# A change to a kernel

A Trainium2 kernel in raw Bass for eight cores. Each change is traced through the code before it is run; then its result is given, and at the end why.

## The inputs

The reference program's inputs, by name, type and shape, before any split over the cores:

~~~text
L0_attn_x: float32 [2, 4096, 2048]
L0_attn_w_dq: float32 [2048, 128]
L0_attn_gamma_q: float32 [128]
L0_attn_w_uq: float32 [128, 2048]
L0_attn_w_dkv: float32 [2048, 192]
L0_attn_gamma_kv: float32 [128]
L0_attn_w_ukv: float32 [128, 1280]
L0_attn_w_o: float32 [4096, 2048]
L0_ffn_w_up: float32 [4096, 2048]
L0_ffn_w_down: float32 [2048, 4096]
~~~

## The kernel

This version passes the check below. Parts that the changes do not touch are left out, as marked.

~~~python
import contextlib
import numpy as np
import ml_dtypes
import concourse.bass as bass
import concourse.mybir as mybir
from concourse.bass_utils import run_bass_kernel_spmd
F32 = mybir.dt.float32
BF16 = mybir.dt.bfloat16
I32 = mybir.dt.int32
AF = mybir.ActivationFunctionType
ALU = mybir.AluOpType
AX = mybir.AxisListType
BFD = ml_dtypes.bfloat16
B, S, D = 2, 4096, 2048
H, NKV = 16, 4
# ... lines 16 to 19 left out
EPS = 1e-5
CSC = float(1.0 / np.sqrt(128.0))
P = 128
NCH = 8
OWN = 8
IFF = 2 * D
NPC = 64
class Counts:
    def __init__(self, at=None):
        self.known = at
        self.at = {}
        self.n = {}
    def up(self, sem, *name, by=1):
        self.n[sem] = self.n.get(sem, 0) + by
        if name:
            self.at[(sem,) + name] = self.n[sem]
    def __call__(self, sem, *name):
        if self.known is None:
            return 1
        return self.known[(sem,) + name]
    def now(self, sem):
        return self.n.get(sem, 0)
# ... lines 42 to 47 left out
def attention_pairs():
    pairs = []
    for i in range(OWN):
        for g in range(NKV):
# ... lines 52 to 54 left out
            for kt in range(0, 4 * i, 2):
                runs.append(([(kt, 0, 0, 512), (kt + 1, 0, 512, 512)], False))
            for r, (tiles, diag) in enumerate(runs):
                pairs.append(Pair(n, tiles, diag, r == 0, r == len(runs) - 1))
# ... lines 59 to 62 left out
SUM_AT = {}
for _k in range(48):
    _at = 20 + 16 * _k // 3
    while _at in SUM_AT or PAIRS[_at].diag:
        _at += 1
    SUM_AT[_at] = _k
STREAM = [("x", k) for k in range(32)]
# ... lines 70 to 80 stand in the diff
    LAND[_it] = 16 * _uses[_s]
RING_END = {s: [it for it in STREAM[:N5] if SLOT[it] == s][-1] for s in (3, 4)}
def build_program():
    first = Counts()
    _write(first)
    second = Counts(first.at)
    return _write(second)
def _write(c):
    nc = bass.Bass("TRN2", target_bir_lowering=False,
                   detect_race_conditions=False)
    def din(name, shape, dtype=F32):
        return nc.dram_tensor(name, list(shape), dtype,
                              kind="ExternalInput").ap()
    x_pc = din("x_pc", (32, P, D))
    x_own = din("x_own", (OWN * P, D))
# ... lines 96 to 101 left out
    w_pc = din("w_pc", (NPC, P, D))
# ... lines 103 to 106 left out
    ropeQ = din("ropeQ", (P, OWN * 64))
# ... lines 108 to 112 left out
    out_own = nc.dram_tensor("out_own", [OWN * P, D], F32,
                             kind="ExternalOutput").ap()
    x1_dram = nc.dram_tensor("x1_dram", [4 * P, D], F32,
                             kind="Internal").ap()
    top = contextlib.ExitStack()
    def sem(name):
        return top.enter_context(nc.semaphore(name))
    with top:
# ... lines 121 to 125 left out
        def at(name, cols, dtype, off, rows=P):
            return nc.alloc_sbuf_tensor_at(name, [rows, cols], dtype, offset=off)
        R_W = region(65536)
        R_Q = region(32768)
        R_Y = region(32768)
        R_R = region(24576)
        R_K = region(32768)
        R_I = region(16384)
        R_S = region(4096)
# ... lines 135 to 140 stand in the diff
        E = [at(f"e{i}", 1024, BF16, R_Y + 24576 + 2048 * i) for i in range(3)]
        wuvb = at("wuvb", 8 * CKV, BF16, R_Y + 24576 + 6144)
        o_ = R_W
        xT = [at(f"xT{i}", D, BF16, o_ + 4096 * i) for i in range(6)]
        wdkvb = at("wdkvb", 16 * 192, BF16, o_ + 24576)
        wdqb = at("wdqb", D, BF16, o_ + 30720)
        wuqb = at("wuqb", D, BF16, o_ + 34816)
        qtok = at("qtok", D, BF16, o_ + 38912)
        rkt = [at(f"rkt{i}", 512, F32, o_ + 43008 + 2048 * i) for i in range(2)]
        rqt = at("rqt", OWN * 64, F32, o_ + 47104)
# ... lines 151 to 166 left out
        ksq = at("ksq", D, BF16, R_I)
        qsq = at("qsq", D, BF16, R_I + 4096)
        wuqf = at("wuqf", D, F32, R_I + 8192)
        wuvf = at("wuvf", 8 * CKV, F32, R_S)
        Wp = [at(f"wp{h}", D, BF16, R_W + 4096 * h) for h in range(H)]
        wob = [at(f"wob{i}", D, BF16, R_I + 4096 * i) for i in range(4)]
        Ob = [at(f"ob{i}", 512, BF16, R_S + 1024 * i) for i in range(2)]
        dg = [at(f"dg{i}", 512, BF16, R_S + 2048 + 1024 * i) for i in range(2)]
        hb = [at(f"hb{q}", IFF, BF16, R_W + 8192 * q) for q in range(OWN)]
        y2 = [at(f"y2_{t}", D, F32, R_Y + 8192 * t) for t in range(4)]
        y2 += [at(f"y2_{t + 4}", D, F32, R_Q + 8192 * t) for t in range(4)]
        yt = [at(f"yt{i}", D, F32, R_K + 16384 + 8192 * i) for i in range(2)]
        y1 = y2[0:4] + [yt[t % 2] for t in range(4)]
        xqT = [at(f"xqT{t}", D, BF16, R_Q + 4096 * t) for t in range(OWN)]
        wq = [at(f"wq{i}", D, BF16, R_K + 4096 * i) for i in range(8)]
        ints = [at(f"ints{i}", D, I32, R_I + 8192 * i) for i in range(2)]
        rl = [at(f"rl{i}", 512, F32, R_S + 2048 * i) for i in range(2)]
        def small(name, cols, dtype=F32):
            nbytes = cols * (2 if dtype == BF16 else 4)
            return at(name, cols, dtype, region((nbytes + 31) // 32 * 32))
        iden = small("iden", P, BF16)
        onesb = small("onesb", P, BF16)
        onesf = small("onesf", P)
        maskb = small("maskb", 32, BF16)
        wsum = small("wsum", NPC)
        wt = small("wt", 4)
        bsA = small("bsA", 60)
        mvA = small("mvA", 20)
        km = small("km", 8)
        qm = small("qm", 8)
        kmx = small("kmx", 1)
        rt = small("rt", 8)
        ex = small("ex", 32)
# ... lines 200 to 206 stand in the diff
        mv1 = small("mv1", OWN * 2)
        bst = small("bst", OWN * 24)
        bst1 = bst
        assert end[0] <= nc.sbuf_usable_end, end[0] - nc.sbuf_usable_end
        ps = top.enter_context(nc.psum_tensor("ps", [P, 4096], F32))
        psb = ps.bitcast(BF16)
        def bank(b):
            return ps[:, b * 512:(b + 1) * 512]
        def bankb(b):
            return psb[:, b * 1024:(b + 1) * 1024]
# ... lines 217 to 223 stand in the diff
        out_stored = sem("out_stored")
        pe1, dve1, act1, pool1 = sem("pe_kv"), sem("dve_kv"), sem("act_kv"), sem("pool_kv")
        pe2, dve2, act2, pool2 = sem("pe_att"), sem("dve_att"), sem("act_att"), sem("pool_att")
        pe3, dve3, act3, pool3 = sem("pe_out"), sem("dve_out"), sem("act_out"), sem("pool_out")
        pe4_, dve4_, act4_, pool4_ = sem("ffn_pe"), sem("ffn_dve"), sem("ffn_act"), sem("ffn_pool")
        NCONST, NWTS = 12 * 16, 2 * 16
        def order(oc):
# ... lines 231 to 233 left out
            else:
                for half in range(2):
                    for q in range(OWN):
                        yield q, half
        T_AFTER_UP = {4: 0, 6: 1}
        T_AFTER_DOWN = {(0, 0): 2, (0, 1): 3, (2, 0): 4, (2, 1): 5, (4, 0): 6, (4, 1): 7}
        def consumed(e, item):
            kind, k = item
            if kind == "x":
                e.wait_ge(pool1, c("pool1", "x", k))
            elif kind == "wo":
                e.wait_ge(pool2, c("pool2", "wo", k))
            elif kind == "ws" and k < 48:
                e.wait_ge(dve2, c("dve2", "ws", k))
            elif kind == "ws":
                e.wait_ge(act3, c("act3", "ws", k))
            else:
                e.wait_ge(pool4_, c("pool", "wq", k))
        def landed(e, item):
            e.wait_ge(ring_landed[SLOT[item]], LAND[item])
        with nc.Block() as blk:
            @blk.sync
            def _(s):
                sources = {"x": x_pc, "wo": wo_pc, "ws": w_pc, "wf": w_pc}
                def piece(item):
                    if PRIOR[item]:
                        consumed(s, PRIOR[item])
                    s.dma_start(out=ring[SLOT[item]][:], in_=sources[item[0]][item[1]]
                                ).then_inc(ring_landed[SLOT[item]], 16)
                def residual(t):
                    s.dma_start(out=y1[t][:], in_=x_own[t * P:(t + 1) * P, :]).then_inc(xres_landed[t], 16)
                for item in STREAM[:N5]:
                    piece(item)
                consumed(s, RING_END[3])
# ... lines 268 to 302 stand in the diff
                s.wait_ge(out_stored, 16 * OWN)
            @blk.gpsimd
            def _(p):
                p.dma_start(out=wdkvb[:], in_=wdkv_t).then_inc(wts, 16)
                p.dma_start(out=wdqb[:], in_=wdq_t).then_inc(wts, 16)
                for n in range(32):
                    landed(p, ("x", n))
                    if n >= 4:
                        p.wait_ge(pe1, c("pe1", "x", n - 4))
                    src = ring[SLOT[("x", n)]]
# ... lines 313 to 320 left out
                for n in range(32):
# ... lines 322 to 324 left out
                    elif n == 0:
                        p.wait_ge(pe1, c("pe1", "qn", NCH - 1))
                    p.tensor_copy(wob[n % 4][:], ring[SLOT[("wo", n)]][:]).then_inc(pool2, 1)
                    c.up("pool2", "wo", n)
                def clip(n):
                    if n >= 8:
                        p.wait_ge(pe4_, c("pe", "w", n - 8))
                    elif n == 4:
                        p.wait_ge(dve3, c("dve3", "xint", 7))
                        p.wait_ge(spilled[2], 16)
                        p.wait_ge(spilled[3], 16)
                    p.wait_ge(dve4_, c("dve", "wint", n))
                    p.tensor_scalar(wq[n % 8][:], ringi[SLOT[("wf", n)]][:], 1.0, -1.0,
                                    op0=ALU.min, op1=ALU.max).then_inc(pool4_, 1)
                    c.up("pool", "wq", n)
                for t in range(OWN):
                    p.wait_ge(dve3, c("dve3", "xint", t))
                    p.wait_ge(pe3, c("pe3", "out", t, 3))
# ... lines 343 to 365 stand in the diff
                def main(r, k):
                    at0 = (r % 2) * 1024
                    if r == 0 and k == 0:
                        e.wait_ge(wts, NWTS)
                    if r >= 2 and k == 0:
                        e.wait_ge(dve1, c("dve1", "z", r - 2))
                    n = 4 * r + k
# ... lines 373 to 386 left out
                def turn(r):
# ... lines 388 to 393 left out
                    for j in range(4):
                        e.transpose(bankb(4)[:, j * P:(j + 1) * P], zt[:, (4 * r + j) * P:(4 * r + j + 1) * P], iden[:])
                        e.transpose(psb[64:128, 4 * 1024 + 512 + j * P:4 * 1024 + 512 + (j + 1) * P],
                                    krb[:, j * 64:(j + 1) * 64], iden[:])
                    e.transpose(bankb(7)[:, 0:P], cqb[:], iden[:]).then_inc(pe1, 1)
                    c.up("pe1", "T", r)
                def knope(r):
# ... lines 401 to 403 left out
                    e.matmul(bank(5), wukb[:, 0:128], zT[:], start=True, stop=True)
                    e.matmul(bank(6), wukb[:, 128:256], zT[:], start=True, stop=True).then_inc(pe1, 1)
                    c.up("pe1", "kn", r)
                def uq(r):
                    e.wait_ge(dve1, c("dve1", "cqT", r))
                    e.matmul(bank(7), cqT[:], wuqb[:, 1536:2048], start=True, stop=True)
                    e.wait_ge(act1, c("act1", "kn", r))
                    e.wait_ge(dve1, c("dve1", "kr", r))
                    for k in range(3):
                        i = e.matmul(bank(4 + k), cqT[:], wuqb[:, k * 512:(k + 1) * 512], start=True, stop=True)
                    i.then_inc(pe1, 1)
                    c.up("pe1", "uq", r)
                def knorm(r):
                    e.wait_ge(dve1, c("dve1", "qrope", r))
                    e.wait_ge(act1, c("act1", "ksq", r))
                    for g in range(NKV):
                        i = e.matmul(bank(7), selb[:, 3 - g:131 - g], ksq[:, g * 512:(g + 1) * 512], start=g == 0, stop=g == 3)
                    i.then_inc(pe1, 1)
                    c.up("pe1", "kn2", r)
                def qturn(r):
                    e.wait_ge(act1, c("act1", "uq", r, 2))
                    for h in range(H):
                        i = e.transpose(bankb(5 + h // 8)[:, h % 8 * P:(h % 8 + 1) * P], qtok[:, h * P:(h + 1) * P], iden[:])
                    i.then_inc(pe1, 1)
                    c.up("pe1", "qT", r)
                def qnorm(r):
                    e.wait_ge(act1, c("act1", "qsq", r))
                    for g in range(NKV):
                        i = e.matmul(bank(5), selb[:, 3 - g:131 - g], qsq[:, g * 512:(g + 1) * 512], start=g == 0, stop=g == 3)
# ... lines 433 to 451 left out
                e.matmul(bank(4)[:, 0:32], onesf[0:4, :], ex[0:4, :], start=True, stop=True).then_inc(pe1, 1)
# ... lines 453 to 493 left out
                def sums(n):
# ... lines 495 to 497 left out
                    for b in range(4):
                        i = e.matmul(bank(7)[:, b:b + 1], Ob[n % 2][0:1, b * P:(b + 1) * P], onesb[0:1, 0:1],
# ... lines 500 to 502 left out
                def spread(n):
                    e.wait_ge(dve2, c("dve2", "dg", n))
                    e.matmul(bank(7), onesb[:], dg[n % 2][:], start=True, stop=True).then_inc(pe2, 1)
# ... lines 506 to 526 left out
                def out(t, k):
                    if t:
                        e.wait_ge(dve3, c("dve3", "y", t - 1, k))
                    elif k == 0:
# ... lines 531 to 533 left out
                    for h in range(H):
                        i = e.matmul(bank(k), Q4[t][:, h * P:(h + 1) * P], Wp[h][:, k * 512:(k + 1) * 512],
# ... lines 536 to 538 left out
                def xturn(t):
                    e.wait_ge(pool3, c("pool3", "xq", t))
                    if t:
                        e.wait_ge(dve3, c("dve3", "xT", t - 1))
                        e.wait_ge(act3, c("act3", "xT", t - 1))
                    else:
                        e.wait_ge(dve3, c("dve3", "su"))
                    for half in range(2):
                        for b in range(8):
                            dc = half * 8 + b
                            i = e.transpose(bankb(6 + half)[:, b * P:(b + 1) * P], xqT[t][:, dc * P:(dc + 1) * P], iden[:])
                        i.then_inc(pe3, 1)
                        c.up("pe3", "xT", t, half)
                for t in range(OWN):
                    for k in range(4):
                        out(t, k)
                        if t == 0 and k == 0:
                            e.wait_ge(dve3, c("dve3", "wtu"))
                            e.matmul(bank(7)[:, 0:2], onesf[:], wt[:, 0:2], start=True, stop=True).then_inc(pe3, 1)
                            c.up("pe3", "su")
                        if k == 0 and t >= 2:
                            xturn(t - 2)
# ... lines 561 to 572 stand in the diff
                            e.wait_ge(act4_, c("act", "hT", q - 1, 3))
                        for b in range(8):
                            k = r * 8 + b
                            i = e.transpose(bankb(bnk)[:, b * P:(b + 1) * P], hb[q][:, k * P:(k + 1) * P], iden[:])
                        i.then_inc(pe4_, 1)
                        c.up("pe", "hT", q, r)
                def matmuls(q, act_of, chunk, start, stop, last, *name):
                    for k in range(16):
                        n = chunk * 4 + k // 4
                        if k % 4 == 0:
                            e.wait_ge(pool4_, c("pool", "wq", n))
                        i = e.matmul(bank(q), act_of(k), wq[n % 8][:, k % 4 * 512:(k % 4 + 1) * 512],
                                     start=start and k == 0, stop=stop and k == 15)
                        if last and k % 4 == 3 and k < 15:
                            i.then_inc(pe4_, 1)
                            c.up("pe", "w", n)
                    i.then_inc(pe4_, 1)
                    c.up("pe", *name)
                    if last:
# ... lines 592 to 598 stand in the diff
                        if q < 4:
                            e.wait_ge(dve3, c("dve3", "y", 7, q))
                        elif q == 6:
                            e.wait_ge(dve3, c("dve3", "xT", 7))
# ... lines 603 to 618 stand in the diff
                        if ic == 7 and q in T_AFTER_UP:
                            hturn(T_AFTER_UP[q])
                for oc in range(4):
                    for q, half in order(oc):
                        if half == 0 and oc:
                            e.wait_ge(dve4_, c("dve", "y", oc - 1, q))
                        elif half == 0:
                            e.wait_ge(act4_, c("act", "hT", q, 3))
                            e.wait_ge(dve4_, c("dve", "hT", q, 2))
                        matmuls(q, lambda k: hb[q][:, (half * 16 + k) * P:(half * 16 + k + 1) * P],
                                8 + oc * 2 + half, half == 0, half == 1, q == 7, "down", oc, q, half)
                        if oc == 0 and (q, half) in T_AFTER_DOWN:
                            hturn(T_AFTER_DOWN[(q, half)])
            @blk.vector
            def _(v):
# ... lines 634 to 636 left out
                def own1():
                    v.wait_ge(dve1, c.now("dve1"))
                v.wait_ge(consts, NCONST)
                done1(v.tensor_scalar(wukb[:], wukf[:], gkc[:], None, op0=ALU.mult))
                done1(v.tensor_scalar(wuqb[:], wuqf[:], gqc[:], None, op0=ALU.mult))
                w3 = ap3(wuvf, 0, [[1024, P], [P, 8], [1, P]])
                done1(v.tensor_tensor(w3, w3, ap3(gbc, 0, [[P, P], [0, 8], [1, P]]), op=ALU.mult))
# ... lines 644 to 646 left out
                done1(v.tensor_tensor(ap3(wuvb, 0, [[1024, P], [P, 8], [1, P]]), w3,
                                      ap3(gw0, 0, [[8, P], [1, 8], [0, P]]), op=ALU.subtract), "weights")
                def norm(r):
# ... lines 650 to 661 left out
                    done1(v.tensor_scalar(var, var, float(EPS), None, op0=ALU.add), "var", r)
                    rk = rkt[r % 2]
                    v.wait_ge(rk_landed[r % 2], 16 * (r // 2 + 1))
                    done1(v.tensor_tensor(ap3(kt1, 0, [[256, P], [128, 2], [64, 2], [1, 64]]),
                                          ap3(ps, at0 + P, [[4096, P], [512, 2], [192, 2], [1, 64]]),
                                          ap3(rk, 0, [[512, P], [128, 2], [64, 2], [1, 64]]), op=ALU.mult))
                    for odd in range(2):
                        done1(v.tensor_tensor(ap3(kt2, odd, [[256, P], [128, 2], [64, 2], [2, 32]]),
                                              ap3(ps, at0 + P + 1 - odd, [[4096, P], [512, 2], [192, 2], [2, 32]]),
                                              ap3(rk, 256 + odd, [[512, P], [128, 2], [64, 2], [2, 32]]), op=ALU.mult))
# ... lines 672 to 674 left out
                    done1(v.tensor_tensor(krb[:], kt1[:], kt2[:], op=ALU.add), "krope", r)
                    v.wait_ge(act1, c("act1", "rstd", r))
                    for k, o_ in enumerate(spots):
                        dst = zt[:, (4 * r + k) * P:(4 * r + k + 1) * P] if k < 4 else cqb[:]
                        done1(v.tensor_scalar(dst, ps[:, o_:o_ + P], mvA[:, 2 * k:2 * k + 1], mvA[:, 2 * k + 1:2 * k + 2],
                                              op0=ALU.subtract, op1=ALU.mult), *(("z", r) if k == 4 else ()))
# ... lines 681 to 749 left out
                def weigh(n):
# ... lines 751 to 754 left out
                    done2(v.reciprocal(r_, bank(7)[:, 0:4]))
                    v.wait_ge(dve2, c.now("dve2"))
                    if n >= 2:
                        v.wait_ge(pe2, c("pe2", "bc", n - 2))
                    done2(v.tensor_tensor(ap3(dg[n % 2], 0, [[512, P], [P, 4], [1, P]]),
                                          ap3(iden, 0, [[P, P], [0, 4], [1, P]]),
                                          ap3(rec, n % 2 * 4, [[8, P], [1, 4], [0, P]]), op=ALU.mult), "dg", n)
                def normed(n):
                    v.wait_ge(pe2, c("pe2", "bc", n))
                    v.wait_ge(dve2, c("dve2", "o", n))
                    done2(v.tensor_tensor(Q4[n // 4][:, n % 4 * 512:(n % 4 + 1) * 512], Ob[n % 2][:], bank(7), op=ALU.mult),
                          "ot", n)
                def wunit(u):
                    v.wait_ge(pe2, c("pe2", "wunit", u))
                    done2(v.tensor_copy(Wp[u // 4][:, u % 4 * 512:(u % 4 + 1) * 512], bank(6)), "wp", u)
                def wsums(k):
                    item = ("ws", k)
                    landed(v, item)
                    done2(v.tensor_reduce(wsum[:, k:k + 1], ring[SLOT[item]][:], axis=AX.X, op=ALU.add,
                                          apply_absolute_value=True), "ws", k)
# ... lines 775 to 790 left out
                def done3(ins, *name):
                    ins.then_inc(dve3, 1)
                    c.up("dve3", *name)
                def own3():
                    v.wait_ge(dve3, c.now("dve3"))
                def done(ins, *name):
                    ins.then_inc(dve4_, 1)
                    c.up("dve", *name)
                def scale(out, k, dn, own):
                    dn(v.tensor_scalar(sc[:, k:k + 1], out, float(EPS), None, op0=ALU.max))
                    own()
                    dn(v.reciprocal(sc[:, 16 + k:17 + k], sc[:, k:k + 1]))
                    own()
                def wint(n):
                    landed(v, ("wf", n))
                    s_ = SLOT[("wf", n)]
                    done(v.tensor_scalar(ringi[s_][:], ring[s_][:], (rsupv if n < 32 else rsdnv)[:], None, op0=ALU.mult),
                         "wint", n)
                def wmean(which, s, rs, dn, own, *name):
                    dn(v.tensor_scalar(s[:], bank(7)[:, 0:1], 1.0 / float(IFF * D), float(EPS), op0=ALU.mult, op1=ALU.max))
                    own()
                    dn(v.reciprocal(rs[:], s[:]), *name)
                    own()
                def xcopy(t):
                    v.wait_ge(pe3, c("pe3", "xT", t, 0))
# ... lines 816 to 821 stand in the diff
                    for k in range(4):
                        cols = y1[t][:, k * 512:(k + 1) * 512]
                        v.wait_ge(pe3, c("pe3", "out", t, k))
                        v.wait_ge(xres_landed[t], 16)
                        done3(v.tensor_tensor(cols, bank(k), cols, op=ALU.add), "y", t, k)
                        own3()
                        done3(v.bn_stats(bst1[:, t * 24 + k * 6:t * 24 + k * 6 + 6], cols))
                        if t == 0 and k == 1:
                            v.wait_ge(pe3, c("pe3", "su"))
                            wmean("su", supv, rsupv, done3, own3, "su")
                        if k == 1 and t >= 2:
                            xcopy(t - 2)
                    own3()
                    m_, r_ = mv1[:, 2 * t:2 * t + 1], mv1[:, 2 * t + 1:2 * t + 2]
                    done3(v.bn_aggr(mv1[:, 2 * t:2 * t + 2], bst1[:, t * 24:t * 24 + 24]))
                    own3()
                    done3(v.tensor_scalar(r_, r_, float(EPS), None, op0=ALU.add), "var", t)
                    v.wait_ge(act3, c("act3", "rstd", t))
                    done3(v.tensor_scalar(y1[t][:], y1[t][:], m_, r_, op0=ALU.subtract, op1=ALU.mult), "x1", t)
                    own3()
                    done3(v.tensor_reduce(sc[:, 32 + t:33 + t], y1[t][:], axis=AX.X, op=ALU.max, apply_absolute_value=True))
                    own3()
                    scale(sc[:, 32 + t:33 + t], t, done3, own3)
                    if t >= 2:
# ... lines 846 to 886 stand in the diff
                        v.wait_ge(res_landed[q - 4], 16)
                    cols = y2[q][:, oc * 512:(oc + 1) * 512]
# ... lines 889 to 915 stand in the diff
                            down(oc, q)
                        for n in wint_after.get((oc, q), ()):
                            wint(n)
                        if oc == 3:
                            own()
                            done(v.bn_aggr(mv[:, q * 2:q * 2 + 2], bst[:, q * 24:q * 24 + 24]))
                            own()
                            done(v.tensor_scalar(mv[:, q * 2 + 1:q * 2 + 2], mv[:, q * 2 + 1:q * 2 + 2], float(EPS), None,
                                                 op0=ALU.add), "mv", q)
                            v.wait_ge(act4_, c("act", "rstd", q))
                            own()
                            done(v.tensor_scalar(y2[q][:], y2[q][:], mv[:, q * 2:q * 2 + 1], mv[:, q * 2 + 1:q * 2 + 2],
                                                 op0=ALU.subtract, op1=ALU.mult), "out", q)
            @blk.scalar
            def _(a):
# ... lines 931 to 942 left out
                def rstd(r):
# ... lines 944 to 946 left out
                    a.wait_ge(act1, c.now("act1"))
                    done1(a.activation(var, var, AF.Exp, scale=-0.5), "rstd", r)
                def qcopy(r):
                    a.wait_ge(pe1, c("pe1", "qT", r))
                    done1(a.activation(Q4[r][:, 1024:2048], bankb(6), AF.Copy))
                    a.wait_ge(act1, c.now("act1"))
# ... lines 953 to 956 left out
                def keys(r):
                    a.wait_ge(pe1, c("pe1", "kn", r))
                    for odd in range(2):
                        done1(a.activation(ap3(Kf, r * D + odd * 512, [[NCH * D, 64], [1024, 2], [1, 512]]),
                                           ap3(ps, 5 * 512, [[4096, 64], [512, 2], [1, 512]], 64 * odd), AF.Copy),
                              *(("kn", r) if odd else ()))
                    a.wait_ge(act1, c.now("act1"))
# ... lines 964 to 967 left out
                def queries(r):
# ... lines 969 to 971 left out
                    for k in range(3):
                        done1(a.activation(ap3(qtok, 32 * k, [[D, P], [P, H], [1, 32]]),
                                           ap3(ps, (4 + k) * 512, [[4096, P], [32, H], [1, 32]]), AF.Copy), "uq", r, k)
# ... lines 975 to 988 left out
                a.wait_ge(act1, c.now("act1"))
                done1(a.activation(rt[0:4, :], rt[0:4, :], AF.Exp, scale=0.5), "root")
                a.wait_ge(dve1, c("dve1", "negB"))
                for k, p_ in enumerate(PAIRS):
# ... lines 993 to 996 left out
                    a.activation(E[k % 3][:, 0:p_.width], ps[:, at0:at0 + p_.width], AF.Exp, scale=CSC,
                                 bias=negB[:, p_.n:p_.n + 1]).then_inc(act2, 1)
                    c.up("act2", "exp", k)
                def done3(ins, *name):
                    ins.then_inc(act3, 1)
                    c.up("act3", *name)
                def wsums(k):
                    item = ("ws", k)
                    landed(a, item)
                    done3(a.activation(ring[SLOT[item]][:], ring[SLOT[item]][:], AF.Abs, accum_out=wsum[:, k:k + 1]), "ws", k)
# ... lines 1007 to 1013 stand in the diff
                    if t >= 2:
                        xcopy(t - 2)
                    r_ = mv1[:, 2 * t + 1:2 * t + 2]
                    a.wait_ge(dve3, c("dve3", "var", t))
                    done3(a.activation(r_, r_, AF.Ln))
                    a.wait_ge(act3, c.now("act3"))
                    done3(a.activation(r_, r_, AF.Exp, scale=-0.5), "rstd", t)
                    for k in rest.get(t, ()):
                        wsums(k)
# ... lines 1023 to 1030 stand in the diff
                def relu(ic, q):
                    k = ic * OWN + q
# ... lines 1033 to 1052 stand in the diff
                    done(a.activation(var, var, AF.Ln))
                    a.wait_ge(act4_, c.now("act"))
                    done(a.activation(var, var, AF.Exp, scale=-0.5), "rstd", q)
    return nc
def _own_rows(cc):
    return (512 * np.arange(OWN)[:, None] + 4 * np.arange(P)[None, :] + cc).reshape(-1)
def _host_inputs(inputs, core):
# ... lines 1060 to 1066 left out
    up = np.asarray(inputs["L0_ffn_w_up"], np.float32)
# ... lines 1068 to 1075 left out
    own = _own_rows(cc)
    cols = np.concatenate([96 * np.arange(H)[:, None] + 32 * k + np.arange(32)[None, :] for k in range(3)]
# ... lines 1078 to 1094 left out
    tq = np.stack([Cq[own], Sq[own]]).reshape(2, OWN, P, QR).transpose(2, 1, 0, 3).reshape(P, OWN * 64)
# ... lines 1096 to 1099 left out
    return {
        "x_pc": x_pc,
        "x_own": np.ascontiguousarray(xs[own]),
        "wdq_t": np.ascontiguousarray(w_dq.reshape(16, P, CQ).transpose(1, 0, 2).reshape(P, 16 * CQ)),
        "wdkv_t": np.ascontiguousarray(w_dkv.reshape(16, P, CKV + KR).transpose(1, 0, 2).reshape(P, 16 * (CKV + KR))),
        "wuq_p": np.ascontiguousarray(w_uq[:, cols]),
# ... lines 1106 to 1129 left out
~~~

## The check

Each version is built for the chip and then run in the instruction-level simulator with its race detector on. The run must end, and the outputs must be finite and agree with the reference within bounds. A version can fail by a data race, a semaphore race, a deadlock, NaN or inf, wrong values, a read of memory that it has not written, or a refusal by the build. The simulator fills memory that was never written with NaN and refuses most reads of bytes that still belong to an earlier tile.

## Change 1, to the kernel above

~~~diff
--- before.py
+++ after.py
@@ -70,11 +70,22 @@
 for k in range(16):
     STREAM += [("wo", 2 * k), ("ws", 3 * k), ("wo", 2 * k + 1), ("ws", 3 * k + 1), ("ws", 3 * k + 2)]
 N5 = len(STREAM)
-STREAM += [("ws", k) for k in range(48, 64)] + [("wf", k) for k in range(NPC)]
+for k in range(48, 64):
+    STREAM.append(("ws", k))
+    if k in (53, 56, 59, 62):
+        STREAM.append(("wf", (k - 53) // 3))
+STREAM += [("wf", k) for k in range(4, NPC)]
+N3 = STREAM.index(("wf", 7))
 SLOT, LAND, PRIOR = {}, {}, {}
-_uses, _user = [0] * 5, [None] * 5
+_uses, _user = [0] * 7, [None] * 7
+_last3 = [(p - N5) % 3 for p in range(N3 - 3, N3)]
 for _p, _it in enumerate(STREAM):
-    _s = _p % 5 if _p < N5 else (_p - N5) % 3
+    if _p < N5:
+        _s = _p % 5
+    elif _p < N3:
+        _s = (_p - N5) % 3
+    else:
+        _s = ([5, 6] + _last3)[(_p - N3) % 5]
     SLOT[_it], PRIOR[_it] = _s, _user[_s]
     _uses[_s] += 1
     _user[_s] = _it
@@ -135,6 +146,7 @@
         Q4 = [at(f"q4_{i}", D, BF16, R_Q + 4096 * i) for i in range(OWN)]
         ring = [at(f"ring{i}", D, F32, R_R + 8192 * i) for i in range(3)]
         ring += [at(f"ring{i + 3}", D, F32, R_Y + 8192 * i) for i in range(2)]
+        ring += [at(f"ring{i + 5}", D, F32, R_I + 8192 * i) for i in range(2)]
         ringi = [r.bitcast(I32) for r in ring]
         Kf = at("kf", NCH * D, BF16, R_K)
         zt = at("zt", S, BF16, R_Y + 16384)
@@ -200,7 +212,8 @@
         negB = small("negB", 32)
         rec = small("rec", 8)
         supv, rsupv, sdnv, rsdnv = small("supv", 1), small("rsupv", 1), small("sdnv", 1), small("rsdnv", 1)
-        srow1, srow2 = small("srow1", OWN), small("srow2", OWN)
+        sq1, sq127, srow2 = small("sq1", OWN), small("sq127", OWN), small("srow2", OWN)
+        up128, dn128 = small("up128", 1), small("dn128", 1)
         hm = small("hm", OWN * 8)
         sc = small("sc", 48)
         mv = small("mv", OWN * 2)
@@ -217,7 +230,7 @@
         consts = sem("consts_landed")
         wts = sem("weights_landed")
         rk_landed = [sem(f"rk_landed{i}") for i in range(2)]
-        ring_landed = [sem(f"ring_landed{i}") for i in range(5)]
+        ring_landed = [sem(f"ring_landed{i}") for i in range(7)]
         xres_landed = [sem(f"xres_landed{t}") for t in range(OWN)]
         spilled = [sem(f"x1_spilled{t}") for t in range(4)]
         res_landed = [sem(f"res_landed{t}") for t in range(4)]
@@ -268,35 +281,22 @@
                 consumed(s, RING_END[4])
                 residual(0)
                 residual(1)
-                for k in (48, 49):
-                    piece(("ws", k))
+                for item in STREAM[N5:N5 + 2]:
+                    piece(item)
                 s.wait_ge(pe2, c("pe2", "pv", len(PAIRS) - 1))
                 s.wait_ge(pe2, c("pe2", "wunit", 63))
                 residual(2)
                 residual(3)
-                for k in range(50, 54):
-                    piece(("ws", k))
+                for item in STREAM[N5 + 2:N5 + 6]:
+                    piece(item)
                 residual(4)
                 residual(5)
-                for k in range(54, 64):
-                    piece(("ws", k))
-                piece(("wf", 0))
-                piece(("wf", 1))
-                s.wait_ge(dve3, c("dve3", "xint", 4))
-                s.wait_ge(spilled[0], 16)
-                residual(6)
-                piece(("wf", 2))
-                s.wait_ge(dve3, c("dve3", "xint", 5))
-                s.wait_ge(spilled[1], 16)
-                residual(7)
-                for k in range(3, 39):
-                    piece(("wf", k))
-                s.wait_ge(pe4_, c("pe", "up", 7, 7))
-                for t in range(4):
-                    s.wait_ge(spilled[t], 16)
-                    s.dma_start(out=y2[4 + t][:], in_=x1_dram[t * P:(t + 1) * P, :]).then_inc(res_landed[t], 16)
-                for k in range(39, NPC):
-                    piece(("wf", k))
+                for item in STREAM[N5 + 6:]:
+                    if item == ("wf", 7):
+                        s.wait_ge(pool3, c("pool3", "xq", 6))
+                    elif item == ("wf", 8):
+                        s.wait_ge(pool3, c("pool3", "xq", 7))
+                    piece(item)
                 for t in range(OWN):
                     s.wait_ge(dve4_, c("dve", "out", t))
                     s.dma_start(out=out_own[t * P:(t + 1) * P, :], in_=y2[t][:]).then_inc(out_stored, 16)
@@ -343,23 +343,13 @@
                     p.tensor_scalar(xqT[t][:], ints[t % 2][:], 127.0, -127.0,
                                     op0=ALU.min, op1=ALU.max).then_inc(pool3, 1)
                     c.up("pool3", "xq", t)
-                    for n in {5: (0, 1), 6: (2,), 7: (3,)}.get(t, ()):
+                    for n in {2: (0,), 3: (1,), 4: (2,), 5: (3,)}.get(t, ()):
                         clip(n)
-                for n in range(4, 32):
-                    clip(n)
-                def hround(q):
-                    for half in range(2):
-                        p.wait_ge(dve4_, c("dve", "hint", q, half))
-                        p.tensor_scalar(hb[q][:, half * D:(half + 1) * D], ints[half][:], 127.0, -127.0,
-                                        op0=ALU.min, op1=ALU.max).then_inc(pool4_, 1)
-                        c.up("pool", "h", q, half)
-                for n in range(32, 35):
-                    clip(n)
-                for q in range(OWN):
-                    hround(q)
-                    for n in {0: (35,), 4: (36, 37, 38, 39)}.get(q, ()):
-                        clip(n)
-                for n in range(40, NPC):
+                    if t in (4, 5):
+                        p.wait_ge(spilled[t - 4], 16)
+                        p.dma_start(out=y1[t + 2][:], in_=x_own[(t + 2) * P:(t + 3) * P, :]
+                                    ).then_inc(xres_landed[t + 2], 16)
+                for n in range(4, NPC):
                     clip(n)
             @blk.tensor
             def _(e):
@@ -561,12 +551,15 @@
                 def hturn(q):
                     for r in range(4):
                         bnk = (q + r % 2) % 8
-                        e.wait_ge(pool4_, c("pool", "h", q, r // 2))
+                        if r < 2:
+                            e.wait_ge(dve4_, c("dve", "hround", q))
+                        else:
+                            e.wait_ge(act4_, c("act", "hround", q))
                         if r >= 2:
                             e.wait_ge(*((act4_, c("act", "hT", q, r - 2)) if r % 2 else (dve4_, c("dve", "hT", q, r - 2))))
                         elif r == 1:
                             if q < 7:
-                                e.wait_ge(act4_, c("act", "relu", 7, q + 1))
+                                e.wait_ge(dve4_, c("dve", "h", 7, q + 1))
                             else:
                                 e.wait_ge(dve4_, c("dve", "y", 0, 0))
                         elif q:
@@ -592,7 +585,7 @@
                         c.at[("pe", "w", n)] = c.now("pe")
                 def up(ic, q):
                     if ic:
-                        e.wait_ge(act4_, c("act", "relu", ic - 1, q))
+                        e.wait_ge(dve4_, c("dve", "h", ic - 1, q))
                     else:
                         e.wait_ge(dve3, c("dve3", "xT", q))
                         e.wait_ge(act3, c("act3", "xT", q))
@@ -603,16 +596,17 @@
                         elif q == 7:
                             e.wait_ge(dve4_, c("dve", "sd"))
                     matmuls(q, lambda k: xqT[q][:, k * P:(k + 1) * P], ic, True, True, q == 7, "up", ic, q)
-                xturn(6)
                 for q in range(OWN):
-                    if q == 4:
+                    up(0, q)
+                    if q == 0:
+                        xturn(6)
+                    if q == 3:
                         xturn(7)
-                    if q == 6:
+                    if q == 5:
                         e.wait_ge(dve3, c("dve3", "wtd"))
                         e.wait_ge(act3, c("act3", "xT", 7))
                         e.matmul(bank(7)[:, 0:2], onesf[:], wt[:, 2:4], start=True, stop=True).then_inc(pe4_, 1)
                         c.up("pe", "sd")
-                    up(0, q)
                 for ic in range(1, 8):
                     for q in range(OWN):
                         up(ic, q)
@@ -816,6 +810,8 @@
                     done3(v.tensor_copy(xqT[t][:, 0:1024], bankb(6)), "xT", t)
                 v.wait_ge(dve2, c.now("dve2"))
                 done3(v.memset(wt[:], 0.0))
+                done3(v.memset(up128[:], 128.0))
+                done3(v.memset(dn128[:], -128.0))
                 own3()
                 done3(v.tensor_reduce(wt[:, 0:1], wsum[:, 0:32], axis=AX.X, op=ALU.add), "wtu")
                 for t in range(OWN):
@@ -846,41 +842,45 @@
                         v.wait_ge(pool3, c("pool3", "xq", t - 2))
                     done3(v.tensor_scalar(ints[t % 2][:], y1[t][:], sc[:, 16 + t:17 + t], 127.0, op0=ALU.mult, op1=ALU.mult),
                           "xint", t)
-                    done3(v.tensor_scalar(srow1[:, t:t + 1], sc[:, t:t + 1], supv[:], 1.0 / 127.0, op0=ALU.mult, op1=ALU.mult),
-                          "xrow", t)
-                    for n in {5: (0, 1), 6: (2,), 7: (3,)}.get(t, ()):
+                    done3(v.tensor_scalar(sq1[:, t:t + 1], sc[:, t:t + 1], supv[:], 1.0 / 127.0, op0=ALU.mult, op1=ALU.mult))
+                    for n in {2: (0,), 3: (1,), 4: (2,), 5: (3,)}.get(t, ()):
                         wint(n)
-                xcopy(6)
+                own3()
+                done3(v.tensor_tensor(sq1[:], sq1[:], sq1[:], op=ALU.mult))
+                own3()
+                done3(v.tensor_scalar(sq127[:], sq1[:], 127.0, None, op0=ALU.mult))
                 v.wait_ge(act3, c("act3", "ws", 63))
                 done3(v.tensor_reduce(wt[:, 2:3], wsum[:, 32:64], axis=AX.X, op=ALU.add), "wtd")
-                xcopy(7)
-                v.wait_ge(pe4_, c("pe", "sd"))
-                wmean("sd", sdnv, rsdnv, done, lambda: v.wait_ge(dve4_, c.now("dve")), "sd")
+                own3()
                 def own():
                     v.wait_ge(dve4_, c.now("dve"))
                 def square(ic, q):
                     k = ic * OWN + q
                     v.wait_ge(act4_, c("act", "relu", ic, q))
                     cols = hb[q][:, ic * 512:(ic + 1) * 512]
-                    done(v.tensor_tensor(cols, rl[k % 2][:], rl[k % 2][:], op=ALU.mult), "h", ic, q)
+                    done(v.tensor_tensor(cols, bank(q), rl[k % 2][:], op=ALU.mult), "h", ic, q)
                     own()
                     done(v.tensor_reduce(hm[:, q * 8 + ic:q * 8 + ic + 1], cols, axis=AX.X, op=ALU.max))
                 def hround(q):
                     own()
                     done(v.tensor_reduce(sc[:, 40 + q:41 + q], hm[:, q * 8:q * 8 + 8], axis=AX.X, op=ALU.max))
                     own()
-                    scale(sc[:, 40 + q:41 + q], 8 + q, done, own)
+                    done(v.tensor_scalar(sc[:, 8 + q:9 + q], sc[:, 40 + q:41 + q], sq1[:, q:q + 1], float(EPS),
+                                         op0=ALU.mult, op1=ALU.max))
+                    own()
+                    done(v.reciprocal(sc[:, 24 + q:25 + q], sc[:, 8 + q:9 + q]))
+                    own()
+                    done(v.tensor_scalar(sc[:, 24 + q:25 + q], sc[:, 24 + q:25 + q], sq127[:, q:q + 1], None, op0=ALU.mult),
+                         "hscale", q)
                     done(v.tensor_scalar(srow2[:, q:q + 1], sc[:, 8 + q:9 + q], sdnv[:], 1.0 / 127.0, op0=ALU.mult, op1=ALU.mult))
                     own()
-                    for half in range(2):
-                        if q:
-                            v.wait_ge(pool4_, c("pool", "h", q - 1, half))
-                        done(v.tensor_scalar(ints[half][:], hb[q][:, half * D:(half + 1) * D], sc[:, 24 + q:25 + q], 127.0,
-                                             op0=ALU.mult, op1=ALU.mult), "hint", q, half)
+                    done(v.tensor_scalar(hb[q][:, 0:D], hb[q][:, 0:D], sc[:, 24 + q:25 + q], 128.0, op0=ALU.mult, op1=ALU.add),
+                         "hround", q)
                 def hcopy(q):
                     for r in (0, 2):
                         v.wait_ge(pe4_, c("pe", "hT", q, r))
-                        done(v.tensor_copy(hb[q][:, r * 1024:(r + 1) * 1024], bankb(q)), "hT", q, r)
+                        done(v.tensor_scalar(hb[q][:, r * 1024:(r + 1) * 1024], bankb(q), 128.0, None, op0=ALU.subtract),
+                             "hT", q, r)
                 def down(oc, q):
                     v.wait_ge(pe4_, c("pe", "down", oc, q, 1))
                     if oc == 0 and q >= 4:
@@ -889,27 +889,36 @@
                     done(v.scalar_tensor_tensor(cols, bank(q), srow2[:, q:q + 1], cols, op0=ALU.mult, op1=ALU.add), "y", oc, q)
                     own()
                     done(v.bn_stats(bst[:, q * 24 + oc * 6:q * 24 + oc * 6 + 6], cols))
+                wint_at = {(0, 0): (4, 5), (0, 1): (6,), (0, 2): (7,), (7, 2): (36, 37), (7, 4): (38, 39)}
+                for ic in range(1, 7):
+                    for k in range(4):
+                        wint_at[ic, 2 * k] = (4 * (ic + 1) + k,)
+                for k in range(4):
+                    wint_at[6, 2 * k + 1] = (32 + k,)
                 for ic in range(8):
                     for q in range(OWN):
-                        if ic == 7:
-                            for n in {0: (32, 33, 34), 1: (35,)}.get(q, ()):
-                                wint(n)
-                        elif q % 2 == 0:
-                            wint(4 * (ic + 1) + q // 2)
+                        for n in wint_at.get((ic, q), ()):
+                            wint(n)
                         square(ic, q)
-                        if ic == 7:
+                        if ic == 0 and q == 0:
+                            xcopy(6)
+                        elif ic == 0 and q == 3:
+                            xcopy(7)
+                        elif ic == 0 and q == 6:
+                            v.wait_ge(pe4_, c("pe", "sd"))
+                            wmean("sd", sdnv, rsdnv, done, own, "sd")
+                        elif ic == 7:
                             hround(q)
                             if q >= 2:
                                 hcopy(q - 2)
-                            for n in {3: (36, 37), 4: (38, 39)}.get(q, ()):
-                                wint(n)
                 down(0, 0)
                 hcopy(6)
                 down(0, 1)
                 hcopy(7)
-                wint_after = {(0, 5): (40, 41), (0, 6): (42, 43), (0, 7): (44, 45, 46, 47, 48, 49, 50),
-                              (1, 1): (51,), (1, 2): (52,), (1, 3): (53,), (1, 4): (54,), (1, 7): (55, 56, 57, 58),
-                              (2, 0): (59,), (2, 1): (60,), (2, 2): (61,), (2, 3): (62,), (2, 7): (63,)}
+                wint_after = {(0, 2): (40,), (0, 3): (41,), (0, 4): (42,), (0, 5): (43,), (0, 6): (44,),
+                              (0, 7): (45, 46, 47, 48, 49, 50, 51, 52),
+                              (1, 1): (53,), (1, 2): (54,), (1, 3): (55,), (1, 4): (56,), (1, 7): (57, 58, 59, 60),
+                              (2, 1): (61,), (2, 2): (62,), (2, 3): (63,)}
                 for oc in range(4):
                     for q in range(OWN):
                         if oc or q >= 2:
@@ -1007,7 +1016,7 @@
                 def xcopy(t):
                     a.wait_ge(pe3, c("pe3", "xT", t, 1))
                     done3(a.activation(xqT[t][:, 1024:2048], bankb(7), AF.Copy), "xT", t)
-                rest = {-1: (48, 49), 0: (50, 51, 52), 1: (53, 54, 55), 2: (56, 57, 58), 3: (59, 60, 61), 4: (62, 63)}
+                rest = {-1: (48, 49), 0: (50, 51, 52), 1: (53, 54), 2: (55,), 3: (56, 57), 4: (58, 59), 5: (60, 61, 62), 6: (63,)}
                 for k in rest[-1]:
                     wsums(k)
                 for t in range(OWN):
@@ -1023,8 +1032,6 @@
                     if t >= 4:
                         a.wait_ge(dve3, c("dve3", "x1", t))
                         a.dma_start(out=x1_dram[(t - 4) * P:(t - 3) * P, :], in_=y1[t][:]).then_inc(spilled[t - 4], 16)
-                xcopy(6)
-                xcopy(7)
                 def done(ins, *name):
                     ins.then_inc(act4_, 1)
                     c.up("act", *name)
@@ -1033,20 +1040,38 @@
                     a.wait_ge(pe4_, c("pe", "up", ic, q))
                     if k >= 2:
                         a.wait_ge(dve4_, c("dve", "h", (k - 2) // OWN, (k - 2) % OWN))
-                    if k < OWN:
-                        a.wait_ge(dve3, c("dve3", "xrow", q))
-                    done(a.activation(rl[k % 2][:], bank(q), AF.Relu, scale=srow1[:, q:q + 1]), "relu", ic, q)
+                    done(a.activation(rl[k % 2][:], bank(q), AF.Relu), "relu", ic, q)
+                def hround(q):
+                    a.wait_ge(dve4_, c("dve", "hscale", q))
+                    done(a.activation(hb[q][:, D:IFF], hb[q][:, D:IFF], AF.Relu, scale=sc[:, 24 + q:25 + q], bias=up128[:]),
+                         "hround", q)
                 def hcopy(q):
                     for r in (1, 3):
                         a.wait_ge(pe4_, c("pe", "hT", q, r))
-                        done(a.activation(hb[q][:, r * 1024:(r + 1) * 1024], bankb((q + 1) % 8), AF.Copy), "hT", q, r)
-                for ic in range(8):
+                        done(a.activation(hb[q][:, r * 1024:(r + 1) * 1024], bankb((q + 1) % 8), AF.Relu, bias=dn128[:]),
+                             "hT", q, r)
+                def reload(t):
+                    a.wait_ge(pe4_, c("pe", "up", 7, 2 * t + 1))
+                    a.wait_ge(spilled[t], 16)
+                    a.dma_start(out=y2[4 + t][:], in_=x1_dram[t * P:(t + 1) * P, :]).then_inc(res_landed[t], 16)
+                for ic in range(7):
                     for q in range(OWN):
                         relu(ic, q)
-                        if ic == 7 and q in T_AFTER_UP:
-                            hcopy(T_AFTER_UP[q])
-                for q in range(2, 8):
-                    hcopy(q)
+                        if ic == 0 and q == 0:
+                            xcopy(6)
+                        elif ic == 0 and q == 3:
+                            xcopy(7)
+                relu(7, 0)
+                for q in range(OWN):
+                    if q < 7:
+                        relu(7, q + 1)
+                    hround(q)
+                    if q >= 2:
+                        hcopy(q - 2)
+                        if q < 6:
+                            reload(q - 2)
+                hcopy(6)
+                hcopy(7)
                 for q in range(OWN):
                     var = mv[:, q * 2 + 1:q * 2 + 2]
                     a.wait_ge(dve4_, c("dve", "mv", q))
~~~

### Trace

1. Inventory, in diff order.
- Constants: `STREAM` interleaves wf0..3 among ws54..63; `SLOT` gains slots 5 and 6 from wf7.
- Tiles: ring[5], ring[6] at `R_I + 8192*i`; `srow1` becomes `sq1`, `sq127`; `up128`, `dn128` are new; `ring_landed` grows to 7.
- sync: residuals 6, 7 and the x1 reloads leave; waits on xq 6 and xq 7 appear.
- gpsimd: clips 0..3 at t=2..5, residual DMAs at t=4, 5, and `hround` removed.
- tensor: new waits in `hturn` and `up`; xturn(6) moves behind up(0,0).
- vector: memsets, sq1 squared, `square` from PSUM, `hround` by +128, `hcopy` minus 128, new wint schedule.
- scalar: new `rest`, unscaled relu, `hround`, `hcopy`, `reload`.

2. Ring slots. Offsets from N5: ws48..53 = 0..5, wf0 = 6, ws54..56 = 7..9, wf1 = 10, ws57..59 = 11..13, wf2 = 14, ws60..62 = 15..17, wf3 = 18, ws63 = 19, wf4..6 = 20..22, wf7 = 23. `_last3` is [2,0,1], so wf9 takes slot 2 (prior wf4), wf10 slot 0 (wf5) and wf11 slot 1 (wf6). wf7 and wf8 have no prior; from wf12 the prior is wf(n-5).

3. Does a landing in slots 5/6 hit live `ints`? ints[0] is last read by xq 6 and ints[1] by xq 7. Sync has `s.wait_ge(pool3, c("pool3", "xq", 6))` before wf7 and xq 7 before wf8. The h path that reused `ints` is gone from both engines. Closed.

4. Can the early interleave lock up?
- ws56 (slot 0) needs clip 0: pool t=2, after wint 0 at DVE t=2, whose wf0 needs ws51 (ACT t=0). ACT wants ws56 only at t=3.
- ws59 needs clip 1 (t=3), wanted at ACT t=4.
- ws62 needs clip 2 (pool t=4, before its spilled wait), wanted at ACT t=5.
- wf3 needs ws60, consumed at ACT t=5 after rstd 5; `var` 5 precedes wint 3 on DVE, so that wait can end.
- wf5 needs clip 3, wf6 needs ws63 (ACT t=6). No cycle.

5. Clips 0..3 write wq[0..3], the first 16384 bytes of R_K; yt starts at +16384. Kf's readers precede pe3 out(t,3), which the pool awaits, and the Trainium skill's TensorE page says MATMULs start and complete in program order. clip(4) keeps its waits on xint 7 and spilled 2, 3.

6. Residual 6 now goes into yt[0], formerly y1[4]. Sync used to wait for xint 4 and spilled[0]. The pool loop waits `c("dve3", "xint", t)` at t=4, then spilled[0]; t=5 is alike. ACT's spill 4 needs ws58, ws59, hence only clip 1. DVE t=6 then receives its 16. Closed.

7. Main wint order. wint n needs clip n-5, which for n-5 >= 8 needs pe "w" n-13.
- n=13 at (2,2): clip 8, w 0, released in up(0,7); done.
- Out-of-order part: wint 32 at (6,1) before 29 at (6,2). wf32 needs clip 27 (wint 27 at (5,6)). wf33 at (6,3) needs clip 28; wf34 at (6,5) needs clip 29, wint at (6,2); wf35 at (6,7) needs clip 30, wint at (6,4). Counts only grow, so a clip waiting on a smaller count is sound.
- (7,4): wf39 needs clip 34, w 26, in up(6,7). (0,4) after down: 42 needs w 29. (0,7): 52 needs w 39, last of down(0,7,1). (1,1): 53 needs w 40, freed at half 0 of q=7; the `else` in `order` puts half outermost, though the branch condition is left out. (2,3): 63 needs w 50 in the same way.

8. PE start: up(0,0), xturn(6), up 1..3, xturn(7), up 4, 5, sd, up 6, 7. Bank 6: up(0,6) waits dve3 xT 7. Bank 7: sd waits act xT 7, up(0,7) waits "sd". DVE runs xcopy(6) after square(0,0), xcopy(7) after (0,3), sd after (0,6); ACT matches. square(0,6) needs up(0,6), which follows sd on PE. No cycle. wtd waits for ws 63, done at ACT t=6.

9. The "xrow" wait vanished from relu. Could rl now overwrite live Ob or dg? relu(0,0) waits pe up(0,0), which waited dve3 "y" 7 0, and DVE passed `v.wait_ge(dve2, c.now("dve2"))` earlier. Ordered.

10. Bank q is now read by relu and then by `square`. square waits relu; up(ic,q) and hturn r=1 wait "h" instead of relu, covering both readers. hturn r=0 waits hround q, later than h(7,q). `tensor_tensor` has one PSUM input, within the PSUM page's limit of one.

11. Arithmetic: bank * relu = relu². sq1 is squared after `own3()`, sq127 = 127·sq1². The scale is 127·sq1²/max(amax·sq1², EPS), so h maps to 0..127. Adding 128 gives 128..255, where bf16 spacing is 1, so the bf16 write rounds to an integer; slightly above 255 rounds to 255. Subtracting 128 restores exact integers, and Relu is harmless on non-negatives. srow2 keeps sc·sdnv/127. Magnitudes reach 127·2048 squared, about 6.8e10, finite in bf16.

12. Same-engine hazards in `hround`: `own()` separates the multiply, reciprocal, scale and use. up128/dn128 are memset, then `own3()`, before ACT's first hscale wait; sq127 is followed by `own3()`. ACT's half of hb was written by squares completed before hscale. hturn r<2 reads columns 0..2047 after dve hround, r>=2 columns 2048..4095 after act hround.

13. Tail progress. ACT q=2: relu(7,3), hround 2, hcopy 0 (hturn 0 follows up(7,4), needs h(7,1)). q=3: hcopy 1 after up(7,6). q=4: hturn 2 after down(0,0,0), needing clips 32..35, wint 35 at (6,7). hturn 3 needs clips to 39, wint at (7,4), ahead of hcopy(3). hturn 5 needs h(7,6), done at DVE q=6 before hcopy 5 at q=7. hturn 7 needs y(0,0), which DVE does before hcopy 6. All terminate.

14. reload(t) writes y2[4+t] over xqT[2t] and xqT[2t+1]; it waits up(7,2t+1) and spilled[t]. PE in-order completion covers 2t. reload(3) needs up(7,7), which follows hturn(1), already fed by ACT q=3. Closed.

15. Small tiles grow about 96 bytes against a limit whose total is not printed. Each new DMA semaphore has one incrementing queue and is awaited at its full count.

16. Weighing: no fault was found. The riskiest new access is wf7 landing over `ints`, closed by the xq 6 wait; next is wint 32 out of order, closed by clip 27 being free already. The version is expected to pass.

Verdict before the run: it passes the check (chance of passing: 86 in 100).

### Result

The version passed the check.

## Why change 1 passed

A near version deadlocked:

~~~text
DeadlockException: Deadlock detected!
simulate(): machine quiescent with 5 timeline(s) still parked — deadlock:
  Core 0: DVE waits for ACT, ACT waits for PE, PE waits for DVE.
  Core 0: DVE is stuck at I-9942 (EventSemaphore, just before kernel.py:861): ffn_act (Sem142) is 0 and must be >= 1. ACT I-11787 (Activation, kernel.py:1045) would add 1, but comes 3 instructions after I-11784, where ACT is stuck; 103 more instructions would add to it.
[cut]
~~~

From that version to this one:

~~~diff
--- before.py
+++ after.py
@@ -901,5 +901,5 @@
                             wint(n)
                         square(ic, q)
-                        if ic == 0 and q == 1:
+                        if ic == 0 and q == 0:
                             xcopy(6)
                         elif ic == 0 and q == 3:
@@ -1033,6 +1033,4 @@
                         a.wait_ge(dve3, c("dve3", "x1", t))
                         a.dma_start(out=x1_dram[(t - 4) * P:(t - 3) * P, :], in_=y1[t][:]).then_inc(spilled[t - 4], 16)
-                xcopy(6)
-                xcopy(7)
                 def done(ins, *name):
                     ins.then_inc(act4_, 1)
@@ -1060,4 +1058,8 @@
                     for q in range(OWN):
                         relu(ic, q)
+                        if ic == 0 and q == 0:
+                            xcopy(6)
+                        elif ic == 0 and q == 3:
+                            xcopy(7)
                 relu(7, 0)
                 for q in range(OWN):
~~~

The change puts `up(0, 0)` first on the tensor queue, ahead of `xturn(6)`, and it moves DVE's copies in among the squares, so ACT's `xcopy(7)` must come after the relus whose squares precede DVE's `xcopy(6)`. The rule comes from the code: each queue stops at its own waits.

`xturn(7)` waits for both copies of block 6. Here ACT does `relu(0, 0)` and then `xcopy(6)`. So `square(0, 0)` can end, DVE reaches `xcopy(6)`, `xturn(7)` runs, and ACT takes `xcopy(7)` only after `relu(0, 3)`. The line that keeps this right is `if ic == 0 and q == 0:` with its `elif` in ACT's loop.

The near version queued both ACT copies ahead of any relu. The message has DVE waiting for `ffn_act` to reach 1, which `relu(0, 0)`, I-11787, is the first to supply, three instructions past the stuck I-11784. `xcopy(7)`'s wait and activation, then relu's wait, fill exactly that gap. PE's parked instruction is not printed, but every other DVE count that PE needs up to `xturn(7)` is given before DVE's first square, so it is `xturn(7)`, waiting for DVE's `xcopy(6)` behind `square(0, 0)`.

The original kernel also had ACT copy first. It was protected because DVE's `xcopy(6)` and `xcopy(7)` preceded every square. Moving DVE's `xcopy(6)` from q 1 to q 0 alone would leave that cycle, since `square(0, 0)` still precedes it (not run).

On a chip. No chip run of this version is shown, and a pass in the simulator leaves that open.

The trace in hindsight. The forecast was right. Step 8 decided it: it interleaved the three queues and checked that ACT's copies sit at the same places as DVE's, though it did not spell out that ACT's `xcopy(7)` placed before `relu(0, 0)` would lock. Recounted: wf7 at offset 23, `_last3` [2,0,1], four wq tiles filling 16384 bytes, clip 34 needing w 26, and 96 bytes of growth all stand. Step 7 and step 13 lean on the partly omitted `order`, and step 15 on an unprinted space total; the pass settles those for this run. Step 16 ranked the wf7 landing as riskiest, while the near version shows the queue order was a real break point.

To carry over. When one engine's order of transposes and matmuls is changed, walk the matching copies on every consuming queue, and check that no copy stands ahead of an instruction which the copy's producer needs through another engine.
